# A change to a kernel

A Trainium2 kernel in raw Bass. Each change is traced through the code before it is run; then its result is given, and at the end why.

## The kernel

This version passes the check below. Parts that the changes do not touch are left out, as marked.

~~~python
from collections import defaultdict
from contextlib import ExitStack
import concourse.bass as bass
from concourse import mybir
P = 128
F32 = mybir.dt.float32
F16 = mybir.dt.float16
BF16 = mybir.dt.bfloat16
I32 = mybir.dt.int32
ALU = mybir.AluOpType
ACT = mybir.ActivationFunctionType
AX = mybir.AxisListType
LN_EPS = 1e-5
ATT_EPS = 1e-5
HEADS = 16
W_EXP = 4
MIN_EXP = 40
H_EXP = 2 * (7 + W_EXP + 1) - 15
SQUARE_EXP = 20
F_EXP = 14
D_EXP = 8
F_H_EXP = 2 * (F_EXP + 4) - 15
EXP_MASK = 0x7F800000
LAG = 4
ATT_STEP = 102
NORM_LEAD = 15
OWED = {-3: 1, -2: 2, -1: 3, 0: 4, 1: 1, 2: -1, 3: -1, 4: -1, 5: -1}
QUIET = range(-4, 1)
TURNED = 8
SPARE = 680
ROWS_FROM = 20
def macaron_program(nc, x_d, wq_d, wk_d, wv_d, wo_d, bo_d, wg_d, wu_d, wd_d, out_d):
    B, L, E = x_d.shape
    X, _, FF = wg_d.shape
    D = E // HEADS
    T = 512
    TT = T // P
    BB = L // T
    NB = B * BB
    SL = FF // P
    NC = X * SL
    NP = 4
    CUTS = (0, SL, 2 * SL, 4 * SL, NC)
    NZ = len(CUTS) - 1
    assert E == P and BB == 2 and FF % P == 0 and L % T == 0 and X % NP == 0
    MAXIMA = [(3, "group_scales", 1), (3, "w_max", (0, 2)), (2, "w_max", (2, 1)), (7, "w_scale", 4), (8, "w_max", (1, 2)), (9, "w_max", (2, 2)),
              (11, "w_scale", 5), (16, "w_max", (0, 3)),
              (17, "w_max", (0, 4)), (18, "w_max", (1, 3)), (20, "w_max", (1, 4)), (21, "w_max", (2, 3)),
              (22, "w_max", (2, 4)), (22, "w_rows", 6), (25, "w_scale", 6), (40, "h_scales", 0)]
    WARM = (11, 1, 1)
    SPREADS = [(5, 4), (11, 5), (25, 6)]
    LATE = {("g", 1): 3, ("u", 1): 4, ("d", 1): 9, ("g", 2): 12, ("u", 2): 13, ("g", 3): 15, ("u", 3): 16, ("d", 2): 17}
    VECTOR_LOW = {(w, x): SL * x + (16 if x >= 4 else 8) + v for w, v in (("g", -5), ("u", -4), ("d", 1)) for x in range(4 - (w == "d"), X)}
    VECTOR_LOW.update({("g", 2): 13, ("u", 2): 14, ("d", 2): 19, ("g", 1): 4, ("u", 1): 5})
    order = [(1, 0), (1, 1), (1, 2), (1, 3), (2, 0), (1, 4), (2, 1), (1, 5), (2, 2), (1, 6), (1, 7)]
    order += [(2, b) for b in range(3, B)]
    segs = [(f, b * BB + j) for f, b in order for j in range(BB)]
    seg_of = {fb: s for s, fb in enumerate(segs)}
    NS = len(segs)
    NU = NS * NC
    parts = [(s, CUTS[z], CUTS[z + 1]) for z in range(NZ) for s in range(2)] + [(s, 0, NC) for s in range(2, NS - 1)]
    parts += [(NS - 1, 0, ROWS_FROM), (NS - 1, ROWS_FROM, NC)]
    units = [(s, c) for s, c0, c1 in parts for c in range(c0, c1)]
    starts, ends_at, u = [], [], 0
    for s, c0, c1 in parts:
        starts.append(u)
        u += c1 - c0
        ends_at.append(u)
    seg_end = {s: u for (s, _, _), u in zip(parts, ends_at)}
    NE = len(parts)
    R0 = 2 * NZ - 2
    NF, N_ALL = seg_end[0], seg_end[1]
    assert B == 8 and len(seg_of) == 2 * NB
    pe_at, act_at, dve_at, pool_at, sp_at = (defaultdict(list) for _ in range(5))
    load, pair, held = defaultdict(int), {}, {}
    def room(t, n):
        share = {t: min(n, SPARE - load[t])}
        if share[t] < min(n, 192):
            return None
        while sum(share.values()) < n:
            t += 1
            share[t] = min(n - sum(share.values()), SPARE)
            if load[t] + share[t] > SPARE:
                return None
        return share
# ... lines 86 to 98 left out
    def gpsimd(t, kind, i, units):
        while any(t + k in pair for k in range(units)):
            t += 1
        pair.update({t + k: "pool" for k in range(units)})
        pool_at[t].append((kind, i))
        return t + units
    def take(t, kind, i, then=None):
        while t in held or t + 1 in held or (then and room(t + 1, T + 64) is None):
            t += 1
        held[t] = held[t + 1] = (kind, i)
        pe_at[t].append((kind, i))
        if then:
            vector(t + 1, then, i, T + 64)
        return t
    normed = {"": 0, "att_": 0}
    def layer_norm(t, i, of):
        t = vector(t, of + "stats", i, SPARE)
        t = vector(t, of + "aggr", i, SPARE // 2)
        pool_at[t].append((of + "rstd", i))
        t = max(t + 2, normed[of])
        for j in range(TT):
            act_at[t + j].append((of + "norm", TT * i + j))
        act_at[t + TT].append((of + "hi", i))
        t = gpsimd(t + TT + 1, of + "lo", i, 1)
        sp_at[t].append((of + "T", i))
        normed[of] = t
        return t + 1
    evacs = []
    def results(t, e):
        evacs.append((t - 1, "down", e))
        t = vector(t, "turn", e, T + 64)
        sp_at[t].append(("turn_out", e))
        pool_at[t + 3].append(("resid", e))
        return t + 6
    load.update({t: -(T + 64) for t in range(NF)})
    def first_use(x):
        return units.index((0, SL * x))
    for x in range(X):
        for w, lead in (("g", -6), ("u", -5), ("d", 0)):
            t = LATE.get((w, x), max(first_use(x) + lead, 0))
            if x:
# ... lines 140 to 143 left out
                else:
                    pool_at[t].append(("w" + w + "_lo", x))
    for t, kind, i in MAXIMA:
        dve_at[t].append((kind, i))
        load[t] += SPARE
# ... lines 149 to 153 left out
    def blocks_of(b):
        return range(b * BB, (b + 1) * BB)
    for s, (f, blk) in enumerate(segs):
# ... lines 157 to 163 left out
        elif s:
            results(ends_at[NE - 2] + LAG + 1, NE - 2)
            t = NU + LAG
            dve_at[t].append(("resid", 0))
        if f == 2:
# ... lines 169 to 262 left out
    FIRST, LAST = -1, NU + LAG + 8
# ... lines 264 to 270 left out
    for t in range(LAG, LAST):
        while made < min(NU, t - LAG + 1 - owed[t]) and not (t == made + LAG and made in starts):
            down_in[t].append(made)
            made += 1
    assert made == NU
    consumer = {"proj_k": "k_evac", "proj_q": "q_evac",
                "proj_v": "v_evac", "wo": "wo_evac",
                "watt_spread": "watt_scale", "spread": "w_scale"}
    turns = [("spread", i) for i in range(3)]
    turns += [held[t] for t in sorted(held) if held.get(t - 1) != held[t]]
    turn = {use: i for i, use in enumerate(turns)}
    evac = {(kind, i): n + 1 for n, (_, kind, i) in enumerate(sorted(evacs))}
    with ExitStack() as ctx:
        def sb(name, shape, dt=F32):
            return ctx.enter_context(nc.sbuf_tensor(name, shape, dt))
        wg_hi, wg_lo = sb("wg_hi", [P, NC * P], F16), sb("wg_lo", [P, NC * P], F16)
        wu_hi, wu_lo = sb("wu_hi", [P, NC * P], F16), sb("wu_lo", [P, NC * P], F16)
        wd_hi, wd_lo = sb("wd_hi", [P, NC * P], F16), sb("wd_lo", [P, NC * P], F16)
        x_tok = sb("x_tok", [P, NB * TT, E])
        n_raw = NC * P
        NR = 3
        names = [("k_act", L), ("k_lin", L), ("q_act", L), ("q_lin", L), ("v_T", 2 * L), ("rden", L), ("num", L),
                 ("k_rep", NR * L), ("q_rep", NR * L), ("kv", NR * L)]
        arena = sb("arena", [P, max(3 * n_raw, sum(n for _, n in names))])
        raw_g, raw_u, raw_d = (arena[:, i * n_raw:(i + 1) * n_raw] for i in range(3))
        part, at = {}, 0
        for name, n in names:
# ... lines 298 to 303 left out
        def ring(name, i):
            return part[name][:, i % NR * L:(i % NR + 1) * L]
        NHF = 4
        def h_sb(n):
            return arena[:, 3 * n_raw + n % NHF * T:3 * n_raw + (n % NHF + 1) * T]
        silu_sb = sb("silu_sb", [P, 3, T])
        NH = 8
# ... lines 311 to 313 left out
        NX = 2
        xn, xa = sb("xn", [P, NX, 2, T], F16), sb("xa", [P, BB, 2, T], F16)
        xn_hi, xn_lo, xa_hi, xa_lo = xn[:, :, 0, :], xn[:, :, 1, :], xa[:, :, 0, :], xa[:, :, 1, :]
        xn_tok = sb("xn_tok", [P, 2, T])
        x_T = xn_tok[:, 1, :]
        half_tok = sb("half_tok", [P, 4, 2, T], F16)
        stats = sb("stats", [P, 4, TT, 6])
# ... lines 321 to 333 left out
        def col(i):
            return scal[:, i:i + 1]
        def cells(j, k, m=1):
            return scal[:, 16 * j + k:16 * j + k + m]
        amax_row, amax_all, pow2, scale, unscale = ([cells(j, k) for k in range(16)] for j in range(5))
        G, U, DN, Q, K, V, O = (0, 3, 6, 9), (1, 4, 7, 10), (2, 5, 8, 11), 12, 13, 14, 15
        def zone(x):
            return sum(SL * x >= cut for cut in CUTS[1:-1])
        h_first, h_scale, gu_unscale = ([col(80 + NZ * j + z) for z in range(NZ)] for j in range(3))
        out_scale, out_rec, att_eps = [col(92 + z) for z in range(NZ + 1)], col(97), col(98)
        out_unscale, bo_col = col(99), col(100)
        def group(n):
            return sum(units[n][1] >= cut for cut in CUTS[1:-1])
        raw_of = (raw_g, raw_u, raw_d)
        PIECES = [(0, 1), (1, 2), (2, 4), (4, 6), (6, 8)]
        def piece(w, i):
            a, b = PIECES[i]
            return raw_of[w][:, a * FF:b * FF]
        psum = [ctx.enter_context(nc.psum_tensor(f"bank{i}", [P, T], F32)) for i in range(8)]
        NG, NUP = 3, 3
        N32 = 4
        gate_ps, up_ps, down_ps, misc_ps = psum[0:3], psum[3:6], psum[6], psum[7]
        rep_d = nc.dram_tensor("rep_scratch", (B, 2, P, L), F32, kind="Internal").ap()
        term_d = nc.dram_tensor("term_scratch", (B, D, P, P), F32, kind="Internal").ap()
        turn_d = nc.dram_tensor("turn_scratch", (NE + NB, T, E), F32, kind="Internal").ap()
        rden_d = nc.dram_tensor("rden_scratch", (B, HEADS, L), F32, kind="Internal").ap()
        sems = {}
        def sem(name):
            if name not in sems:
                sems[name] = ctx.enter_context(nc.semaphore(name))
            return sems[name]
        x_rows = x_d.rearrange("b l e -> (b l) e")
        out_rows = out_d.rearrange("b l e -> (b l) e")
        def block_rows(rows, blk):
            return rows[blk * T:(blk + 1) * T, :].rearrange("(t p) e -> p t e", p=P)
        def x_block(blk):
            return x_tok[:, blk * TT:(blk + 1) * TT, :]
        def x_flat(blk):
            return x_block(blk).rearrange("p t e -> p (t e)")
        def cols(j, n=T):
            return slice(j * n, (j + 1) * n)
        def by_vector(w, x):
            return x == 0 or (w, x) in VECTOR_LOW
        def low_of(w, x):
            return sem(f"w{w}_lo" if by_vector(w, x) else f"w{w}_lo_pool")
        def low_count(w, x):
            return sum(by_vector(w, y) == by_vector(w, x) for y in range(x + 1))
        SPREAD = [(0, 1), (1, 1), (2, 1), (3, 2), (5, 1), (6, 3), (9, 3)]
        NROOT = 4
        def scaled_by(w, z):
            return "gud".index(w) + 1 if z == 0 else z + 3 + (w == "d" or z > 1)
        def top_half(j):
            return amax_row[j].bitcast(BF16)[:, 1:2].to_broadcast([P, P])
        def added(r):
            return 16 * (r // D * (D - 1) + r % D)
# ... lines 389 to 391 left out
            def load_x(blk):
                sp.dma_start(x_block(blk), block_rows(x_rows, blk)).then_inc(sem(f"x_in{blk}"), 16)
            def turn_out(kind, i, to):
                sp.wait_ge(sem("turn"), evac[kind, i])
                for k in range(P // Q32):
                    sp.dma_start(turn_d[to, :, cols(k, Q32)].rearrange("(s p) n -> p s n", p=Q32),
                                 turn_sb[cols(k, Q32), :].rearrange("p (s n) -> p s n", n=Q32)
                                 ).then_inc(sem("turn_out"), 16)
            load_x(0)
            def load_w(w, i):
                pair = slice(*PIECES[i])
                if w < 2:
                    sp.dma_start(piece(w, i).rearrange("p (x f) -> p x f", f=FF),
                                 (wg_d, wu_d)[w][pair, :, :].rearrange("x e f -> e x f")).then_inc(sem(f"w{w}_in{i}"), 16)
                else:
                    sp.dma_start(piece(w, i).rearrange("p (c e) -> p c e", e=E),
                                 wd_d[pair, :, :].rearrange("x (j p) e -> p (x j) e", p=P)).then_inc(sem(f"w{w}_in{i}"), 16)
# ... lines 409 to 493 left out
        def _(pe):
            def take_turn(kind, i):
                before = turn[kind, i] - 1
                if before >= 0:
                    was, k = turns[before]
                    pe.wait_ge(sem(consumer[was]), k + 1)
            def spread(i):
                k, m = SPREAD[i]
                if i < NROOT:
                    pe.wait_ge(sem("w_square"), k + m)
                elif i < NROOT + 2:
                    pe.wait_ge(sem("w_max"), 3 * (i - NROOT) + 1)
                else:
                    pe.wait_ge(sem("w_row"), 1)
                if i >= NROOT:
                    take_turn("spread", i)
                elif i:
                    pe.wait_ge(sem("root_power"), i)
                for j in range(m):
                    if i < NROOT:
                        made = pe.matmul(misc_ps[:, k + j:k + j + 1], ones_half[:, :], amax_row[k + j].bitcast(BF16)[:, 1:2], start=True, stop=True)
                        continue
                    made = pe.matmul(misc_ps[:, cols(j, P)], top_half(k + j), ident_half[:, :], start=True, stop=True)
                made.then_inc(sem("spread"), 1)
            def norm_T(s, t):
                if s == 0:
                    pe.wait_ge(sem("norm_late" if t else "norm"), max(t, 1))
                else:
                    if t == 0:
                        pe.wait_ge(sem("x_T_first"), 1)
                    pe.wait_ge(sem("norm_late"), TT + t)
                bank = up_ps[NUP - 1] if s == 0 and t >= TT // 2 else down_ps
                made = pe.transpose(bank[:, cols(t, P)], xn_tok[:, 0, cols(t, P)], ident[:, :])
# ... lines 527 to 530 left out
            def gate_raw(n, part, start, stop):
                return pe.matmul(gate_ps[n % NG][:, part], raw_g[:, cols(n, P)], x_T[:, part], start=start, stop=stop)
            def firsts():
                pe.wait_ge(sem("w0_in0"), 16)
                pe.wait_ge(sem("x_T_first"), 1)
                for n in range(NG):
                    gate_raw(n, cols(0, T // 2), True, False)
                    if n == 1:
                        spread(1)
                pe.wait_ge(sem("x_T_second"), 1)
                for n in range(NG):
                    gate_raw(n, cols(1, T // 2), False, True).then_inc(sem("gate"), 1)
                spread(2)
                pe.wait_ge(sem("xn_hi"), 1)
                for n in range(NG):
                    if n == 0:
                        pe.wait_ge(sem("wu_first"), 1)
                    elif n == NG - 1:
                        pe.wait_ge(sem("wu_hi"), 1)
                    pe.matmul(up_ps[n][:, :], wu_hi[:, cols(n, P)], xn_hi[:, 0, :], start=True, stop=False)
                pe.wait_ge(sem("lo_first"), 1)
                for n in range(NG):
                    pe.matmul(up_ps[n][:, :], wu_hi[:, cols(n, P)], xn_lo[:, 0, :], start=False, stop=False)
                norm_T(1, 0)
                norm_T(1, 1)
                pe.wait_ge(sem("wu_lo"), 1)
                for n in range(NG):
                    pe.matmul(up_ps[n][:, :], wu_lo[:, cols(n, P)], xn_hi[:, 0, :], start=False, stop=True).then_inc(sem("up"), 1)
                norm_T(1, 2)
                norm_T(1, 3)
            def gate_high(n):
                s, c = units[n]
                i, bank = s % NX, gate_ps[n % NG]
                if c == 0:
                    pe.wait_ge(sem("lo_second"), 1) if s == 1 else pe.wait_ge(sem(f"xn_T{i}"), 16 * (s // NX))
                if s == 0 and c % SL == 0 or n == N32:
                    pe.wait_ge(sem("wg_hi"), c // SL + 1)
                if n >= NG:
                    pe.wait_ge(sem("silu"), n - NG + 1)
                if n < N32:
                    return
                pe.matmul(bank[:, :], wg_hi[:, cols(c, P)], xn_hi[:, i, :], start=True, stop=False)
                pe.matmul(bank[:, :], wg_hi[:, cols(c, P)], xn_lo[:, i, :], start=False, stop=False)
            def gate_low(n):
                s, c = units[n]
                if n < N32:
                    gate_raw(n, slice(0, T), True, True).then_inc(sem("gate"), 1)
                    return
                if s == 0 and c % SL == 0 or n == N32:
                    pe.wait_ge(low_of("g", c // SL), low_count("g", c // SL))
                pe.matmul(gate_ps[n % NG][:, :], wg_lo[:, cols(c, P)], xn_hi[:, s % NX, :], start=False, stop=True
                          ).then_inc(sem("gate"), 1)
            def up(n):
                s, c = units[n]
                i, bank = s % NX, up_ps[n % NUP]
                if s == 0 and c % SL == 0:
                    pe.wait_ge(sem("wu_hi"), c // SL + 1)
                if n >= NF + NUP:
                    pe.wait_ge(sem("h_lo"), n - NUP - NF + 1)
                elif n >= NUP:
                    pe.wait_ge(sem("h"), n - NUP + 1)
                pe.matmul(bank[:, :], wu_hi[:, cols(c, P)], xn_hi[:, i, :], start=True, stop=False)
                pe.matmul(bank[:, :], wu_hi[:, cols(c, P)], xn_lo[:, i, :], start=False, stop=False)
                if s == 0 and c % SL == 0:
                    pe.wait_ge(low_of("u", c // SL), low_count("u", c // SL))
                pe.matmul(bank[:, :], wu_lo[:, cols(c, P)], xn_hi[:, i, :], start=False, stop=True).then_inc(sem("up"), 1)
            def down(n):
                s, c = units[n]
                i = n % NH
                if n == NU - 1:
                    pe.wait_ge(sem("h_lo_half"), 1)
                elif n >= NF:
                    pe.wait_ge(sem("h_lo"), n - NF + 1)
                else:
                    pe.wait_ge(sem("h_lo_first"), n + 1)
                if s == 0 and c % SL == 0:
                    pe.wait_ge(sem("wd_hi"), c // SL + 1)
                if n == 0:
                    pe.wait_ge(sem("lo_second"), 1)
# ... lines 610 to 613 left out
                if n >= starts[-1]:
                    if n == starts[-1]:
                        pe.wait_ge(sem("wo_evac"), NB)
                    if n == NU - 1:
                        down_rows(n, 0).then_inc(sem("down_rows"), 1)
                        down_rows(n - 1, 1)
# ... lines 620 to 622 left out
                    down_rows(n, 0)
                    if n < NU - 2:
                        down_rows(n, 1).then_inc(sem("down"), 1)
                    return
                pe.matmul(down_ps[:, :], wd_hi[:, cols(c, P)], h_hi[:, i, :], start=first, stop=False)
                pe.matmul(down_ps[:, :], wd_hi[:, cols(c, P)], h_lo[:, i, :], start=False, stop=False)
                if s == 0 and c % SL == 0:
                    pe.wait_ge(low_of("d", c // SL), low_count("d", c // SL))
                pe.matmul(down_ps[:, :], wd_lo[:, cols(c, P)], h_hi[:, i, :], start=False, stop=last
                          ).then_inc(sem("down"), 1)
            def down_rows(n, half):
                c, i = units[n][1], n % NH
                first, last = n in starts, n + 1 in ends_at
                for t in (2 * half, 2 * half + 1):
                    out = (misc_ps, down_ps)[half][:, cols(t, P)]
                    pe.matmul(out, h_hi[:, i, cols(t, P)], wd_hi[:, cols(c, P)],
                              start=first and t % 2 == 0, stop=False)
                    pe.matmul(out, h_lo[:, i, cols(t, P)], wd_hi[:, cols(c, P)], start=False, stop=False)
                    made = pe.matmul(out, h_hi[:, i, cols(t, P)], wd_lo[:, cols(c, P)], start=False, stop=last and t % 2 == 1)
                return made
            def project(w, j):
                pe.matmul(misc_ps[:, :], watt_hi[w], xa_hi[:, j, :], start=True, stop=False)
                pe.matmul(misc_ps[:, :], watt_hi[w], xa_lo[:, j, :], start=False, stop=False)
                return pe.matmul(misc_ps[:, :], watt_lo[w], xa_hi[:, j, :], start=False, stop=True)
            def idle(k):
                for _ in range(k):
                    pe.matmul(gate_ps[0][:, 0:P], ones[:, :], ones[:, :], start=True, stop=True)
            pe.wait_ge(sem("pool_half"), 1)
            idle(WARM[0])
            pe.wait_ge(sem("pool_const"), 1)
            spread(0)
            norm_T(0, 0)
            norm_T(0, 1)
            idle(WARM[1])
            norm_T(0, 2)
            norm_T(0, 3)
            idle(WARM[2])
            firsts()
            for n in range(FIRST, LAST):
                if NG <= n < NU:
                    gate_high(n)
                    gate_low(n)
                if n == NG:
                    spread(3)
                if NG <= n < NU:
                    up(n)
                for kind, i in pe_at[n]:
                    if kind == "spread":
                        spread(i)
                for i in down_in[n]:
                    down(i)
                for kind, i in pe_at[n]:
                    if kind == "norm_T":
                        norm_T(i)
                    elif kind == "proj_k":
                        pe.wait_ge(sem(f"xa_T{i % BB}"), 16 * (i // BB + 1))
                        pe.wait_ge(sem("watt_turned"), 16)
                        take_turn(kind, i)
                        project(1, i % BB).then_inc(sem("proj_k"), 1)
                    elif kind == "proj_q":
                        take_turn(kind, i)
                        project(0, i % BB).then_inc(sem("proj_q"), 1)
                    elif kind == "proj_v":
                        take_turn(kind, i)
                        project(2, i % BB).then_inc(sem("proj_v"), 1)
                    elif kind == "wo":
                        pe.wait_ge(sem("out_lo"), i // BB + 1)
                        take_turn(kind, i)
                        j = cols(i % BB)
                        pe.matmul(misc_ps[:, :], watt_hi[3], out_hi[:, j], start=True, stop=False)
                        pe.matmul(misc_ps[:, :], watt_hi[3], out_lo[:, j], start=False, stop=False)
                        pe.matmul(misc_ps[:, :], watt_lo[3], out_hi[:, j], start=False, stop=True
                                  ).then_inc(sem("wo"), 1)
                    elif kind == "watt_spread":
                        pe.wait_ge(sem("watt_row"), 4)
                        take_turn(kind, i)
                        for j in range(4):
                            made = pe.matmul(misc_ps[:, cols(j, P)], top_half(Q + j), ident_half[:, :], start=True, stop=True)
                        made.then_inc(sem("watt_spread"), 1)
        @block.scalar
        def _(act):
            def norm(blk, t, k, out, of=0):
                act.activation(xn_tok[:, of, cols(t, P)], x_tok[:, blk * TT + t, :], ACT.Identity,
                               bias=shift[:, k, t:t + 1], scale=rstd[:, k, t:t + 1]).then_inc(sem(out), 1)
            def weight_high(w, hi, raw, of, x):
                z = zone(x)
                act.wait_ge(sem("w_scale"), scaled_by(w, z))
                act.activation(hi[:, cols(x, FF)], raw[:, cols(x, FF)], ACT.Copy, scale=scale[of[z]]
                               ).then_inc(sem(f"w{w}_hi"), 1)
                if not by_vector(w, x):
                    act.activation(raw[:, cols(x, FF)], raw[:, cols(x, FF)], ACT.Copy, scale=scale[of[z]]
                                   ).then_inc(sem(f"w{w}_scaled"), 1)
            def square(j):
                x, w = divmod(j, 3)
                act.wait_ge(sem(f"w{w}_in{x}"), 16)
                if j:
                    act.wait_ge(sem("w_square"), j)
                act.activation(down_sb[:, :], raw_of[w][:, cols(x, FF)], ACT.Square, scale=2.0 ** -SQUARE_EXP,
                               accum_out=amax_row[j]).then_inc(sem("w_square"), 1)
            def silu(n):
                act.wait_ge(sem("gate"), n + 1)
                if n >= 3:
                    act.wait_ge(sem("h"), n - 2)
                act.activation(silu_sb[:, n % 3, :], gate_ps[n % NG][:, :], ACT.Silu, scale=unscale[G[group(n)]] if n >= N32 else 1.0
                               ).then_inc(sem("silu"), 1)
            def high(n):
                act.wait_ge(sem("h"), n + 1)
                if n >= NH:
                    act.wait_ge(sem("down"), n - NH + 1)
                act.activation(h_hi[:, n % NH, :], up_ps[n % NUP][:, :] if n >= NF else h_sb(n), ACT.Copy).then_inc(sem("h_hi"), 1)
            def down_evac(e):
                act.wait_ge(sem("down"), ends_at[e])
                act.wait_ge(sem("turn"), evac["down", e] - 1)
                act.wait_ge(sem("out_scale"), NZ + 1)
                act.activation(down_sb[:, :], down_ps[:, :], ACT.Copy, scale=out_scale[NZ]).then_inc(sem("down_evac"), 1)
            act.wait_ge(sem("pool_half"), 1)
            act.activation(warm[:, :], minus_half[:, :], ACT.Silu)
            square(G[0])
            act.wait_ge(sem("shift"), 1)
            norm(0, 0, 0, "norm")
            act.wait_ge(sem("norm_half"), 1)
            j = cols(0, T // 2)
            act.activation(x_T[:, j], down_ps[:, j], ACT.Copy).then_inc(sem("x_T_first"), 1)
            square(U[0])
            act.wait_ge(sem("x_T_first"), 1)
            act.wait_ge(sem("x_T_second"), 1)
            act.activation(xn_hi[:, 0, :], x_T, ACT.Copy).then_inc(sem("xn_hi"), 1)
            square(DN[0])
            act.wait_ge(sem("w_scale"), 2)
            for half, made in ((0, "wu_first"), (1, "wu_hi")):
                j = cols(half, FF // 2)
                act.activation(wu_hi[:, j], raw_u[:, j], ACT.Copy, scale=scale[U[0]]).then_inc(sem(made), 1)
            silu(0)
            weight_high("g", wg_hi, raw_g, G, 0)
            silu(1)
            square(G[1])
            act.wait_ge(sem("norm_T"), 2)
            act.activation(xn_hi[:, 1, :], down_ps[:, :], ACT.Copy).then_inc(sem("xn_hi"), 1)
            square(U[1])
            silu(2)
            weight_high("d", wd_hi, raw_d, DN, 0)
            for n in range(FIRST, LAST):
                if n - LAG in ends_at[2 * NZ:-1]:
                    down_evac(ends_at.index(n - LAG))
                if 3 <= n < NU:
                    silu(n)
                if 0 <= n - 1 < NU:
                    high(n - 1)
                for kind, i in act_at[n]:
                    if kind == "wg_hi":
                        weight_high("g", wg_hi, raw_g, G, i)
                    elif kind == "wu_hi":
                        weight_high("u", wu_hi, raw_u, U, i)
                    elif kind == "wd_hi":
                        weight_high("d", wd_hi, raw_d, DN, i)
                    elif kind == "norm":
                        k, t = divmod(i, TT)
                        if t == 0:
                            act.wait_ge(sem("shift"), k)
                            act.wait_ge(sem("lo"), k - 2) if k > 2 else act.wait_ge(sem("norm_T"), k)
                        norm(segs[k][1], t, k % 2, "norm")
                    elif kind == "hi":
                        act.wait_ge(sem("norm"), TT * (i - 1) + 1)
                        if i >= 4:
                            act.wait_ge(sem(f"xn_T{i % NX}"), 16 * ((i - 2) // NX))
                        act.activation(half_tok[:, i % 2, 0, :], xn_tok[:, 0, :], ACT.Copy).then_inc(sem("hi"), 1)
                    elif kind == "att_norm":
                        a, t = divmod(i, TT)
                        if t == 0:
                            act.wait_ge(sem("att_shift"), a + 1)
                            if a:
                                act.wait_ge(sem("att_lo"), a)
                        norm(a, t, 2 + a % 2, "att_norm", 1)
                    elif kind == "att_hi":
                        act.wait_ge(sem("att_norm"), TT * (i + 1))
                        if i >= BB:
                            act.wait_ge(sem(f"xa_T{i % BB}"), 16 * (i // BB))
                        act.activation(half_tok[:, 2 + i % 2, 0, :], xn_tok[:, 1, :], ACT.Copy).then_inc(sem("att_hi"), 1)
                    elif kind == "k_evac":
                        b, j = divmod(i, BB)
                        act.wait_ge(sem("proj_k"), i + 1)
                        if b:
                            act.wait_ge(sem("store_k"), 16 * b)
                            act.wait_ge(sem("z_scan"), BB * b)
                            act.wait_ge(sem("q_z"), BB * b)
# ... lines 808 to 848 left out
        def _(dve):
            def norm_stats(blk, k, out):
                for t in range(TT):
                    made = dve.bn_stats(stats[:, k, t, :], x_tok[:, blk * TT + t, :])
                made.then_inc(sem(out), 1)
            def norm_aggr(k, done, value, out):
                dve.wait_ge(sem(done), value)
                for t in range(TT):
                    made = dve.bn_aggr(mean_var[:, k, t, :], stats[:, k, t, :])
                made.then_inc(sem(out), 1)
            def piece_max(w, i, to):
                dve.wait_ge(sem(f"w{w}_in{i}"), 16)
                dve.tensor_reduce(to, piece(w, i), AX.X, ALU.max, apply_absolute_value=True).then_inc(sem("w_max"), 1)
            def norm_eps(blk, part, value):
                dve.wait_ge(sem("mean_lead"), value)
                dve.tensor_scalar(var_eps[:, blk, part], mean_var[:, blk, part, 1], LN_EPS, None, ALU.add).then_inc(sem("eps_lead"), 1)
            def norm_shift():
                dve.wait_ge(sem("rstd_lead"), 1)
                dve.scalar_tensor_tensor(shift[:, 0, 0:2], mean_var[:, 0, 0:2, 0], -1.0, rstd[:, 0, 0:2],
                                         ALU.mult, ALU.mult).then_inc(sem("shift"), 1)
            def norm_late(blk, t):
                dve.wait_ge(sem("rstd_lead"), 2 * blk + t // 2 + 1)
                if blk:
                    dve.wait_ge(sem("norm_T"), 1)
                dve.tensor_scalar(xn_tok[:, 0, cols(t, P)], x_tok[:, blk * TT + t, :], mean_var[:, blk, t, 0:1],
                                  rstd[:, blk, t:t + 1], ALU.subtract, ALU.mult).then_inc(sem("norm_late"), 1)
            def lead_stats(blk, t):
                return dve.bn_stats(stats[:, blk, t, :], x_tok[:, blk * TT + t, :])
            def lead_aggr(blk, t):
                return dve.bn_aggr(mean_var[:, blk, t, :], stats[:, blk, t, :])
            def row_maxima(i):
                k, m = SPREAD[i]
                dve.wait_ge(sem("w_max"), 10)
                dve.tensor_reduce(cells(0, k, m), amax_part[:, :, :], AX.X, ALU.max).then_inc(sem("w_row"), 1)
            def root_power(i):
                k, m = SPREAD[i]
                dve.wait_ge(sem("spread"), i + 1)
                for j in range(m):
                    made = dve.tensor_scalar(pow2[k + j].bitcast(I32), misc_ps[:, k + j:k + j + 1].bitcast(I32), 24, 23,
                                             ALU.logical_shift_right, ALU.logical_shift_left)
                made.then_inc(sem("root_power"), 1)
            def root_unscale(i):
                k, m = SPREAD[i]
                dve.wait_ge(sem("root_power"), i + 1)
                for j in range(k, k + m):
                    made = dve.tensor_scalar(unscale[j], pow2[j], 2.0 ** -124, 2.0 ** (64 + SQUARE_EXP - F_EXP), ALU.max, ALU.mult)
                made.then_inc(sem("root_unscale"), 1)
            def root_scale(i):
                k, m = SPREAD[i]
                dve.wait_ge(sem("root_unscale"), i + 1)
                dve.reciprocal(cells(3, k, m), cells(4, k, m)).then_inc(sem("w_scale"), 1)
            def take_scale(k, m, out):
                made = dve.tensor_reduce(cells(1, k, m), misc_ps[:, 0:m * P].rearrange("p (m q) -> p m q", q=P), AX.X, ALU.max)
# ... lines 902 to 909 left out
                for j in range(k, k + m):
                    made = dve.tensor_scalar(unscale[j], pow2[j], 2.0 ** -MIN_EXP, 2.0 ** -(D_EXP if j == DN[1] else W_EXP), ALU.max, ALU.mult)
                made.then_inc(sem("scale_step"), 1)
                chain["scale"] += 1
                dve.wait_ge(sem("scale_step"), chain["scale"])
                dve.reciprocal(cells(3, k, m), cells(4, k, m)).then_inc(sem(out), 1)
            def weight_scale(i):
                dve.wait_ge(sem("spread"), i + 1)
                take_scale(*SPREAD[i], "w_scale")
            def group_scales(z):
                dve.wait_ge(sem("w_scale"), scaled_by("u", z))
                exp = F_H_EXP if z < 2 else H_EXP
                dve.tensor_scalar(h_first[z], scale[G[z]], 2.0 ** -exp, None, ALU.mult)
                dve.tensor_scalar(gu_unscale[z], unscale[G[z]], unscale[U[z]], 0.5 * 2.0 ** exp, ALU.mult, ALU.mult
                                  ).then_inc(sem("h_first"), 1)
            def group_out(z):
                dve.wait_ge(sem("w_scale"), scaled_by("d", z))
                dve.wait_ge(sem("h_first"), z + 1)
                dve.tensor_scalar(out_scale[z], gu_unscale[z], unscale[DN[z]], None, ALU.mult).then_inc(sem("out_scale"), 1)
            def weight_low(w, hi, lo, raw, of, x):
                dve.wait_ge(sem(f"w{w}_hi"), x + 1)
                dve.scalar_tensor_tensor(lo[:, cols(x, FF)], raw[:, cols(x, FF)], scale[of[zone(x)]], hi[:, cols(x, FF)],
                                         ALU.mult, ALU.subtract).then_inc(low_of(w, x), 1)
            def h(n):
                dve.wait_ge(sem("silu"), n + 1)
                dve.wait_ge(sem("up"), n + 1)
                if n in starts[0:2 * NZ:2]:
                    dve.wait_ge(sem("h_first"), group(n) + 1)
                elif n == N_ALL:
                    dve.wait_ge(sem("h_scales"), 1)
                if NHF <= n < NF:
                    dve.wait_ge(sem("h_lo_first"), n - NHF + 1)
                dve.scalar_tensor_tensor(up_ps[n % NUP][:, :] if n >= NF else h_sb(n), silu_sb[:, n % 3, :],
                                         (h_scale if n >= N_ALL else h_first)[group(n)],
                                         up_ps[n % NUP][:, :],
                                         ALU.mult, ALU.mult).then_inc(sem("h"), 1)
            def low(n):
                dve.wait_ge(sem("h_hi"), n + 1)
                for j, made in ((slice(0, T), "h_lo"),) if n < NU - 1 else ((cols(0, T // 2), "h_lo_half"), (cols(1, T // 2), "h_lo")):
                    dve.tensor_tensor(h_lo[:, n % NH, j], up_ps[n % NUP][:, j], h_hi[:, n % NH, j], ALU.subtract
                                      ).then_inc(sem(made), 1)
            def down_add(e):
# ... lines 952 to 966 left out
            def turn_squares(kind, i):
                if evac[kind, i] > 1:
                    dve.wait_ge(sem("turn_out"), 16 * (P // Q32) * (evac[kind, i] - 1))
                dve.transpose(turn_sb[:, :], down_sb[:, :]).then_inc(sem("turn"), 1)
# ... lines 971 to 975 left out
            dve.wait_ge(sem("stats_lead"), 1)
            lead_aggr(0, 0)
            lead_aggr(0, 1).then_inc(sem("mean_lead"), 1)
            lead_stats(0, 3).then_inc(sem("stats"), 1)
            norm_eps(0, slice(0, 2), 1)
            dve.wait_ge(sem("stats"), 1)
            lead_aggr(0, 2)
            lead_aggr(0, 3).then_inc(sem("mean_lead"), 1)
            norm_eps(0, slice(2, 4), 2)
            norm_shift()
            norm_late(0, 1)
            dve.wait_ge(sem("x_in1"), 16)
            lead_stats(1, 0)
            lead_stats(1, 1).then_inc(sem("stats_lead"), 1)
            norm_late(0, 2)
            norm_late(0, 3)
            dve.wait_ge(sem("stats_lead"), 2)
            lead_aggr(1, 0)
            lead_aggr(1, 1).then_inc(sem("mean_lead"), 1)
            root_power(0)
            norm_eps(1, slice(0, 2), 3)
            dve.wait_ge(sem("norm_T"), 1)
            j = cols(1, T // 2)
            dve.tensor_copy(x_T[:, j], up_ps[NUP - 1][:, j]).then_inc(sem("x_T_second"), 1)
            root_unscale(0)
            lead_stats(1, 2)
            root_scale(0)
            norm_late(1, 0)
            norm_late(1, 1)
            root_power(1)
            lead_stats(1, 3).then_inc(sem("stats"), 1)
            root_unscale(1)
            lead_aggr(1, 2)
            root_scale(1)
            dve.wait_ge(sem("stats"), 2)
            lead_aggr(1, 3).then_inc(sem("mean_lead"), 1)
            group_scales(0)
            norm_eps(1, slice(2, 4), 4)
            root_power(2)
            weight_low("u", wu_hi, wu_lo, raw_u, U, 0)
            root_unscale(2)
            norm_late(1, 2)
            root_scale(2)
            norm_late(1, 3)
            weight_low("g", wg_hi, wg_lo, raw_g, G, 0)
            h(0)
            dve.wait_ge(sem("xn_hi"), 2)
            dve.tensor_tensor(xn_lo[:, 1, :], down_ps[:, :], xn_hi[:, 1, :], ALU.subtract).then_inc(sem("lo_second"), 1)
            h(1)
            root_power(3)
            group_out(0)
            root_unscale(3)
            weight_low("d", wd_hi, wd_lo, raw_d, DN, 0)
            root_scale(3)
            for n in range(FIRST, LAST):
                if 2 <= n < NU:
                    h(n)
                if n - LAG + 1 in ends_at[:2 * NZ]:
                    down_add(ends_at.index(n - LAG + 1))
                if NF <= n - 1 < NU:
                    low(n - 1)
                for kind, i in dve_at[n]:
                    if kind == "w_max":
                        w, j = i
                        piece_max(w, j, amax_row[3 * j + w] if j < 3 else amax_part[:, w, j - 3:j - 2])
                    elif kind == "wg_lo":
                        weight_low("g", wg_hi, wg_lo, raw_g, G, i)
                    elif kind == "wu_lo":
                        weight_low("u", wu_hi, wu_lo, raw_u, U, i)
                    elif kind == "wd_lo":
                        weight_low("d", wd_hi, wd_lo, raw_d, DN, i)
                    elif kind == "root_power":
                        root_power(i)
                    elif kind == "root_unscale":
                        root_unscale(i)
                    elif kind == "root_scale":
                        root_scale(i)
                    elif kind == "group_scales":
                        group_scales(i)
                    elif kind == "w_rows":
                        row_maxima(i)
                    elif kind == "w_scale":
                        weight_scale(i)
                        if i > NROOT:
                            group_scales(i - 3)
                        group_out(i - 3)
                    elif kind == "h_scales":
                        dve.wait_ge(sem("out_scale"), NZ)
                        dve.tensor_reduce(out_scale[NZ], scal[:, 92:92 + NZ], AX.X, ALU.max).then_inc(sem("out_scale"), 1)
                        dve.wait_ge(sem("out_scale"), NZ + 1)
                        dve.reciprocal(out_rec, out_scale[NZ]).then_inc(sem("out_rec"), 1)
                        dve.wait_ge(sem("out_rec"), 1)
# ... lines 1068 to 1146 left out
                    elif kind == "watt_lo":
                        dve.wait_ge(sem("watt_hi"), i + 1)
                        dve.scalar_tensor_tensor(watt_half[:, 4 + i, :], watt_raw[i][:, :], scale[Q + i], watt_half[:, i, :],
                                                 ALU.mult, ALU.subtract).then_inc(sem("watt_lo"), 1)
        @block.gpsimd
        def _(pool):
            def row_scale(k, of, i):
                pool.wait_ge(sem(of + "mean_var"), i + 1 if of else i - 1)
                pool.tensor_scalar(var_eps[:, k, :], mean_var[:, k, :, 1], LN_EPS, None, ALU.add).then_inc(sem("pool_step"), 1)
                pool.tensor_scalar(shift[:, k, :], mean_var[:, k, :, 0], -1.0, None, ALU.mult)
                chain["step"] += 1
                pool.wait_ge(sem("pool_step"), chain["step"])
                pool.tensor_tensor(rstd[:, k, :], var_eps[:, k, :], minus_half[:, :], ALU.pow).then_inc(sem("pool_step"), 1)
                chain["step"] += 1
                pool.wait_ge(sem("pool_step"), chain["step"])
                pool.tensor_tensor(shift[:, k, :], shift[:, k, :], rstd[:, k, :], ALU.mult).then_inc(sem(of + "shift"), 1)
            chain = {"step": 0}
            def weight_low(w, hi, lo, raw, x):
                pool.wait_ge(sem(f"w{w}_scaled"), low_count(w, x))
                pool.tensor_tensor(lo[:, cols(x, FF)], raw[:, cols(x, FF)], hi[:, cols(x, FF)], ALU.subtract
                                   ).then_inc(low_of(w, x), 1)
            def low(n):
                pool.wait_ge(sem("h_hi"), n + 1)
                if n >= NH:
                    pool.wait_ge(sem("down"), n - NH + 1)
                pool.tensor_tensor(h_lo[:, n % NH, :], h_sb(n), h_hi[:, n % NH, :], ALU.subtract).then_inc(sem("h_lo_first"), 1)
            pool.memset(ident[:, :], 0.0).then_inc(sem("pool_zero"), 1)
            pool.memset(ident_half[:, :], 0.0).then_inc(sem("pool_zero"), 1)
            pool.memset(ones[:, :], 1.0)
            pool.memset(ones_half[:, :], 1.0)
            pool.memset(att_eps, ATT_EPS)
            pool.memset(minus_half[:, :], -0.5).then_inc(sem("pool_half"), 1)
            pool.wait_ge(sem("pool_zero"), 2)
            for eye in (ident, ident_half):
                made = pool.affine_select(out=eye[:, :], in_=eye[:, :], compare_op=ALU.not_equal, fill=1.0,
                                          base=0, pattern=[[-1, P]], channel_multiplier=1)
            made.then_inc(sem("pool_const"), 1)
            pool.wait_ge(sem("pool_half"), 1)
            for step, (k, part) in enumerate((k, cols(half, 2)) for k in range(2) for half in range(2)):
                pool.wait_ge(sem("eps_lead"), step + 1)
                pool.tensor_tensor(rstd[:, k, part], var_eps[:, k, part], minus_half[:, part], ALU.pow).then_inc(sem("rstd_lead"), 1)
                if step == 2:
                    pool.wait_ge(sem("xn_hi"), 1)
                    pool.tensor_tensor(xn_lo[:, 0, :], x_T, xn_hi[:, 0, :], ALU.subtract).then_inc(sem("lo_first"), 1)
            for n in range(FIRST, LAST):
                if 0 <= n - 1 < NF:
                    low(n - 1)
                for kind, i in pool_at[n]:
                    if kind == "wg_lo":
                        weight_low("g", wg_hi, wg_lo, raw_g, i)
                    elif kind == "wu_lo":
                        weight_low("u", wu_hi, wu_lo, raw_u, i)
                    elif kind == "wd_lo":
                        weight_low("d", wd_hi, wd_lo, raw_d, i)
                    elif kind == "resid":
                        blk = segs[parts[i][0]][1]
                        pool.wait_ge(sem("turn_out"), 16 * (P // Q32) * evac["down", i])
                        if i > R0:
                            pool.wait_ge(sem("resid"), 16 * (i - R0))
                        pool.dma_start(x_block(blk), turn_d[i, :, :].rearrange("(t p) e -> p t e", p=P), accum_op=ALU.add
                                       ).then_inc(sem("resid"), 16)
                    elif kind == "rstd":
                        row_scale(i % 2, "", i)
                    elif kind == "att_rstd":
                        row_scale(2 + i % 2, "att_", i)
                    elif kind == "lo":
                        pool.wait_ge(sem("hi"), i - 1)
                        pool.tensor_tensor(half_tok[:, i % 2, 1, :], xn_tok[:, 0, :], half_tok[:, i % 2, 0, :], ALU.subtract
                                           ).then_inc(sem("lo"), 1)
                    elif kind == "att_lo":
                        pool.wait_ge(sem("att_hi"), i + 1)
                        pool.tensor_tensor(half_tok[:, 2 + i % 2, 1, :], xn_tok[:, 1, :], half_tok[:, 2 + i % 2, 0, :],
                                           ALU.subtract).then_inc(sem("att_lo"), 1)
                    elif kind == "att_resid":
                        pool.wait_ge(sem("turn_out"), 16 * (P // Q32) * evac["wo", i])
                        if i:
                            pool.wait_ge(sem("att_resid"), 16 * i)
                        pool.dma_start(x_block(i), turn_d[NE + i, :, :].rearrange("(t p) e -> p t e", p=P), accum_op=ALU.add
                                       ).then_inc(sem("att_resid"), 16)
                    elif kind == "out_lo":
                        for j in range(BB):
                            pool.wait_ge(sem("out_hi"), BB * i + j + 1)
                            made = pool.tensor_tensor(out_lo[:, cols(j)], num[:, cols(j)], out_hi[:, cols(j)], ALU.subtract)
                        made.then_inc(sem("out_lo"), 1)
                    elif kind == "q_z":
# ... lines 1232 to 1268 left out
_INS = ['L0_attn_x', 'L0_attn_Wq', 'L0_attn_Wk', 'L0_attn_Wv', 'L0_attn_Wo', 'L0_attn_bo',
        'L0_ffn_Wg', 'L0_ffn_Wu', 'L0_ffn_Wd']
def kernel(**inputs):
# ... lines 1272 to 1277 left out
    for name in _INS:
        a = _np.ascontiguousarray(inputs[name])
        arrays[f"in_{name}"] = a
        args.append(nc.dram_tensor(f"in_{name}", a.shape, _mybir.dt.from_np(a.dtype), kind="ExternalInput").ap())
    shape = inputs['L0_attn_x'].shape
    out = nc.dram_tensor("out_0", shape, _mybir.dt.float32, kind="ExternalOutput").ap()
# ... lines 1284 to 1287 left out
~~~

## The check

Each version is built for the chip and then run in the instruction-level simulator with its race detector on. The run must end, and the outputs must be finite and agree with the reference within bounds. A version can fail by a data race, a semaphore race, a deadlock, NaN or inf, wrong values, a read of memory that it has not written, or a refusal by the build. The simulator fills memory that was never written with NaN and refuses most reads of bytes that still belong to an earlier tile.

## Change 1, to the kernel above

~~~diff
--- before.py
+++ after.py
@@ -43,7 +43,7 @@
     CUTS = (0, SL, 2 * SL, 4 * SL, NC)
     NZ = len(CUTS) - 1
     assert E == P and BB == 2 and FF % P == 0 and L % T == 0 and X % NP == 0
-    MAXIMA = [(3, "group_scales", 1), (3, "w_max", (0, 2)), (2, "w_max", (2, 1)), (7, "w_scale", 4), (8, "w_max", (1, 2)), (9, "w_max", (2, 2)),
+    MAXIMA = [(2, "wd_lo", 0), (3, "root_power", 3), (3, "root_unscale", 3), (3, "root_scale", 3), (3, "group_scales", 1), (3, "w_max", (0, 2)), (2, "w_max", (2, 1)), (7, "w_scale", 4), (8, "w_max", (1, 2)), (9, "w_max", (2, 2)),
               (11, "w_scale", 5), (16, "w_max", (0, 3)),
               (17, "w_max", (0, 4)), (18, "w_max", (1, 3)), (20, "w_max", (1, 4)), (21, "w_max", (2, 3)),
               (22, "w_max", (2, 4)), (22, "w_rows", 6), (25, "w_scale", 6), (40, "h_scales", 0)]
@@ -662,7 +662,7 @@
                 if NG <= n < NU:
                     gate_high(n)
                     gate_low(n)
-                if n == NG:
+                if n == SL + 1:
                     spread(3)
                 if NG <= n < NU:
                     up(n)
@@ -758,15 +758,16 @@
             square(G[1])
             act.wait_ge(sem("norm_T"), 2)
             act.activation(xn_hi[:, 1, :], down_ps[:, :], ACT.Copy).then_inc(sem("xn_hi"), 1)
+            high(0)
+            weight_high("d", wd_hi, raw_d, DN, 0)
+            silu(2)
             square(U[1])
-            silu(2)
-            weight_high("d", wd_hi, raw_d, DN, 0)
             for n in range(FIRST, LAST):
                 if n - LAG in ends_at[2 * NZ:-1]:
                     down_evac(ends_at.index(n - LAG))
                 if 3 <= n < NU:
                     silu(n)
-                if 0 <= n - 1 < NU:
+                if 1 <= n - 1 < NU:
                     high(n - 1)
                 for kind, i in act_at[n]:
                     if kind == "wg_hi":
@@ -1011,22 +1012,20 @@
             lead_aggr(1, 3).then_inc(sem("mean_lead"), 1)
             group_scales(0)
             norm_eps(1, slice(2, 4), 4)
+            dve.wait_ge(sem("xn_hi"), 1)
+            dve.tensor_tensor(xn_lo[:, 0, :], x_T, xn_hi[:, 0, :], ALU.subtract).then_inc(sem("lo_first"), 1)
+            norm_late(1, 2)
             root_power(2)
+            norm_late(1, 3)
+            root_unscale(2)
             weight_low("u", wu_hi, wu_lo, raw_u, U, 0)
-            root_unscale(2)
-            norm_late(1, 2)
             root_scale(2)
-            norm_late(1, 3)
             weight_low("g", wg_hi, wg_lo, raw_g, G, 0)
             h(0)
             dve.wait_ge(sem("xn_hi"), 2)
             dve.tensor_tensor(xn_lo[:, 1, :], down_ps[:, :], xn_hi[:, 1, :], ALU.subtract).then_inc(sem("lo_second"), 1)
             h(1)
-            root_power(3)
             group_out(0)
-            root_unscale(3)
-            weight_low("d", wd_hi, wd_lo, raw_d, DN, 0)
-            root_scale(3)
             for n in range(FIRST, LAST):
                 if 2 <= n < NU:
                     h(n)
@@ -1185,9 +1184,6 @@
             for step, (k, part) in enumerate((k, cols(half, 2)) for k in range(2) for half in range(2)):
                 pool.wait_ge(sem("eps_lead"), step + 1)
                 pool.tensor_tensor(rstd[:, k, part], var_eps[:, k, part], minus_half[:, part], ALU.pow).then_inc(sem("rstd_lead"), 1)
-                if step == 2:
-                    pool.wait_ge(sem("xn_hi"), 1)
-                    pool.tensor_tensor(xn_lo[:, 0, :], x_T, xn_hi[:, 0, :], ALU.subtract).then_inc(sem("lo_first"), 1)
             for n in range(FIRST, LAST):
                 if 0 <= n - 1 < NF:
                     low(n - 1)
~~~

### Trace

1. The diff in order.
 - `MAXIMA`: adds `wd_lo` 0 at trip 2 and `root_power`, `root_unscale`, `root_scale` 3 at trip 3 of the Vector loop. Touches `wd_lo`, `misc_ps` columns 3:5, `pow2`, `unscale`, `scale`, and `load[2]`, `load[3]`.
 - PE: `spread(3)` moves from `n == NG` (3) to `n == SL + 1`. Touches `misc_ps` 3:5 and `spread`.
 - Scalar prologue: `high(0)` is brought forward, `weight_high("d", ..., 0)` goes before `silu(2)`, `square(U[1])` goes last, and the loop's `high` starts at 1.
 - Vector prologue: gains `xn_lo[:, 0, :]` with `lo_first`, reorders `norm_late(1, 2)`, `norm_late(1, 3)` and `root_power(2)`, and loses the root steps 3 and `wd_lo` 0.
 - Pool: loses `xn_lo[:, 0, :]` and its wait on `xn_hi`.

2. Sizes. `square` writes `down_sb[:, :]` from `cols(x, FF)`, and `down_sb` pairs with the T = 512 wide `down_ps`, so FF = 512, SL = 4, NC = 32. CUTS = (0, 4, 8, 16, 32). Units 0..3 are s=0 c=0..3, units 4..7 are s=1 c=0..3, and unit 8 is s=0 c=4. `spread(3)` is now at n = 5.

3. Does PE reach n = 5 without needing scale 4? Expert 1's gate and up weights need `w_scale >= scaled_by("g", 1)` = 4, which comes from `root_scale(3)`. At n = 4, `n == N32` waits `wg_hi >= c // SL + 1` = 1, since c = 0. The wait for 2 comes at n = 8. Before `spread(3)` at n = 5, PE needs `silu >= 1, 2, 3` and `h >= 1, 2`, all from prologues. If `down(0)` falls at n = 4, it needs `wd_hi` 1, `wd_lo` 1 and `h_lo_first` 1. Vector trip 2 gives `wd_lo` after `h(2)`, which waits `silu` 3 and `up` 3, both reached earlier. No cycle here.

4. Scalar prologue. `high(0)` waits `h >= 1`. Vector `h(0)` needs `silu` 1 and `up` 1; `silu(0)` is already issued, and `up` comes from `firsts`. `weight_high("d")` waits `w_scale >= 3`; `root_scale(2)` precedes `h(0)` on Vector. `silu(2)` waits `gate` 3, from `firsts`. `square(U[1])` is j = 4 and waits `w_square >= 4`, given by `square(G[1])`. Then `spread(3)`'s wait `w_square >= k + m` = 5 is met. At loop trip 3 Scalar issues `silu(3)` and `high(2)` before expert 1's weight waits `w_scale >= 4`, so PE n = 5 does not need that trip. The `h_hi` order remains 0, 1, 2, and `1 <= n - 1` removes exactly the duplicate of 0.

5. Moved `xn_lo[:, 0, :]`. Vector waits `xn_hi >= 1`; Scalar makes it after `x_T_second`, which Vector incremented earlier. `x_T` has its first half from Scalar before `xn_hi` and its second half from Vector before `xn_hi`. PE waits `lo_first` before reading. Both SBUF inputs span all 128 partitions, so both start in quadrant 0. Closed by `dve.wait_ge(sem("xn_hi"), 1)`.

6. Reordered `norm_late(1, 2)`: it waits `rstd_lead >= 2 * 1 + 1 + 1` = 4. Pool's fourth `pow` waits `eps_lead` 4, given by the `norm_eps(1, slice(2, 4), 4)` issued just before. Pool lost only the subtraction between steps. `norm_late(1, 3)` now comes after `root_power(2)`, which waits `spread` 3. PE makes that in `firsts` before `norm_T(1, 0)`, so there is no loop back to it.

7. Vector trip 3. After `h(3)` comes `root_power(3)`, waiting `spread >= 4`; then `root_unscale(3)`, `root_scale(3)` and `group_scales(1)`, which waits `w_scale >= 4` and finds it. The dispatch has branches for all these names. `wd_lo` 0 waits `wd_hi >= 1` and increments `wd_lo`, since `by_vector` holds for x = 0.

8. Who protects `misc_ps` columns 3:5 between `spread(3)` and `root_power(3)`? The next writer of that bank is `spread(4)`. `SPREADS` gives `(5, 4)`, and PE handles `pe_at[n]`'s spreads after `up(n)`. The placing lines after `MAXIMA` are left out, but the constant puts it at trip 5. `SPREAD[4] = (5, 1)`, so it runs `pe.matmul(misc_ps[:, cols(0, P)], top_half(5), ...)`, covering columns 0..127 and thus 3 and 4.

9. Its waits. For i = 4: `pe.wait_ge(sem("w_max"), 3 * (i - NROOT) + 1)` = 1, then `take_turn`. `turns` begins with spreads 0, 1, 2, so the entry before spread 4 is `("spread", 2)`, taking trip 5 as the first held one; the wait is `w_scale >= 3`, which is `root_scale(2)`. Spread 3 is not in `turns`.

10. Earlier, `root_power(3)` stood in Vector's prologue, before the first `w_max` at trip 2. The wait `w_max >= 1` therefore covered the read of columns 3:5. Now `(2, "w_max", (2, 1))` runs at trip 2 and `root_power(3)` at trip 3. Count 1 of `w_max` arrives before the read, and no longer covers it.

11. Does another wait between the two spreads on PE cover it? `up(5)` waits `h >= 5 - 3 + 1` = 3, made by `h(2)` at trip 2, also before `root_power(3)`. `gate_high(5)` stands before `spread(3)`. Downs come after the spread loop. Even at trip 6, `up(6)` would wait `h >= 4`, from `h(3)`, which still precedes `root_power(3)` in its trip.

12. Result: after `spread(3)` PE runs the three matmuls of `up(5)` and then writes `misc_ps` 0:128, while Vector reads columns 3 and 4 of the same bank with no wait ordering them. The Trainium skill's PSUM page says a PE write and a Vector read of one bank × quadrant must be semaphore-guarded and are not arbitrated. Should the write win, the scales for `G[1]` and `U[1]` would also come from wrong bits.

13. Remaining places. `square(U[1])` writes `down_sb` later than before, while `down_add(0)` is at Vector trip 7 (body left out); Vector trip 3's wait on `spread` 4, itself behind `w_square` 5, orders them. The larger `load[2]` and `load[3]` only steer placement; `vector` is left out.

14. Weighing: no deadlock appears, and the moved reads have their writers. The one open pair is `spread(4)`'s write against `root_power(3)`'s read of `misc_ps`, unordered on any timing if spread 4 sits at trip 5 as `SPREADS` says. The forecast is a data race on that bank.

Verdict before the run: it fails with a data race (chance of passing: 13 in 100).

### Result

The version failed with a data race.

~~~text
PsumBankConflict: PSUM bank conflict (core 0): PE WRITE(bank7) and the earlier DVE READ(bank7) both use PSUM bank 7, partitions 0-31, and nothing orders them: the earlier instruction is DVE instruction #53 and engine PE is only synchronized with DVE instructions through #50.
Prior Instruction I-21056 : DVE TensorScalarPtr out=[dt.int32@scal_set+36:[[104, 128], [1, 1]]] in=[dt.int32@bank7_set+4:[[512, 128], [1, 1]], 24, 23] op0=AluOpType.logical_shift_right reverse0=False op1=AluOpType.logical_shift_left reverse1=False apply_transpose=False is_tensor_scalar_addr=False is_scalar_tensor_tensor=False is_tensor_tensor_scan=False negate_second_output=False  update:S[root_power]++1
Current Instruction I-1078 :  PE Matmult wait:S[w_scale]>=3 out=[dt.float32@bank7_set:[[512, 128], [1, 128]]] in=[dt.bfloat16@ident_half_set:[[128, 128], [1, 128]], dt.bfloat16@scal_set+11:[[208, 128], [0, 128]]] start_tensor_calc=True stop_tensor_calc=True tile_size=(128, 128) tile_position=(0, 0)  update:S[spread]++1
  Fil
~~~

## Trying a fix

Steps 8 to 11 found this. The writer with `S[w_scale]>=3` is `spread(4)`; DVE #53, reading bank7 and updating `root_power`, is `root_power(3)`. PE is synchronized only through DVE #50. The repair must make `spread(4)` wait for `root_power` 4.

~~~diff
--- before.py
+++ after.py
@@ -508,4 +508,5 @@
                 if i >= NROOT:
                     take_turn("spread", i)
+                    pe.wait_ge(sem("root_power"), NROOT)
                 elif i:
                     pe.wait_ge(sem("root_power"), i)
~~~

`root_power` reaches 4 only when `root_power(3)` has finished reading bank 7, so `spread(4)` must follow it. A deadlock is unlikely: `root_power(3)` needs `spread` 4, which PE issues earlier in trip 5, and `h(3)`, whose `silu(3)` and `up(3)` need nothing after that spread. Later spreads find the count already reached. What remains is a second fault in left-out lines, such as placements moved by the larger `load[2]` and `load[3]`. Chance of passing: 80 in 100.

The patched version passed the check.

The run confirms that the wait closes the race and brings no deadlock in the simulator; the patched version was not run on a chip. It cures the fault. At spreads 5 and 6 the added wait is already met. It gives up an overlap: what PE has after `spread(4)` in trip 5 now waits with it for `root_power(3)`. Any down of that trip is among it; the lines that place the downs are partly left out. A wait there on `w_scale` 4, from `root_scale(3)`, would also order the read, but later.

## Why change 1 failed

Before the change, `root_power(3)` stood in Vector's prologue, ahead of the first `w_max`, so count 1 covered its read. It also stood ahead of `h(2)`, so the wait of `up(5)` for `h` 3 covered it too. The move to trip 3 put both increments ahead of the read.

The rule is in the message and in the Trainium skill's PSUM page: a PE write and a Vector read of one bank × quadrant need an ordering. A chip does not arbitrate; overlap there raises an error or returns wrong data. Here the simulator's read came first; a chip was not run.

The trace in hindsight. The forecast was right. Steps 8 to 11 decided it, and their counts hold: `SPREAD[3]` = (3, 2) gives `w_square` 5 and columns 3 and 4; `up(5)` waits for `h` 3, and `up(6)` for `h` 4, made before trip 3's `root_power(3)`.

Step 8 rested on left-out placing lines for trip 5, and step 2 took FF = 512 from a `down_sb` whose shape is not printed. The message settles the important doubt: its `w_scale` count shows that spread 2 was the turn before, as step 9 assumed. The patched version passed, so no second fault was hidden behind this one in the check.

To carry over. When a read of a shared PSUM bank moves later on its engine, list the counts that the bank's next writer, and the instructions before it on its engine, wait for. Check that at least one of those increments still comes after the read: on the read itself or on a later compute instruction or drain of its engine, or behind a wait on such an increment.
